# A change to a kernel

A Trainium2 kernel in raw Bass. Each change is traced through the code before it is run; then its result is given, and at the end why.

## The inputs

From the reference program:

~~~python
kernel_name = 'mk_seq_preln_d1_jaxref_r8_5037b3'
~~~

The reference program's inputs, by name, type and shape:

~~~text
L0_attn_x: float32 [8, 512, 128]
L0_attn_norm_w: float32 [128]
L0_attn_Wq: float32 [128, 128]
L0_attn_Wk: float32 [128, 128]
L0_attn_Wv: float32 [128, 128]
L0_attn_Wqf: float32 [8, 16]
L0_attn_Wkf: float32 [8, 16]
L0_attn_Wout: float32 [256, 128]
L0_ffn_gate_W: float32 [128, 8]
L0_ffn_mlp_W1: float32 [4, 128, 512]
L0_ffn_mlp_b1: float32 [4, 512]
L0_ffn_mlp_W2: float32 [4, 512, 128]
L0_ffn_mlp_b2: float32 [4, 128]
L0_ffn_kan_ln_g0: float32 [4, 128]
L0_ffn_kan_ln_b0: float32 [4, 128]
L0_ffn_kan_sl_W0: float32 [4, 1024, 256]
L0_ffn_kan_sl_b0: float32 [4, 256]
L0_ffn_kan_ln_g1: float32 [4, 256]
L0_ffn_kan_ln_b1: float32 [4, 256]
L0_ffn_kan_sl_W1: float32 [4, 2048, 128]
L0_ffn_kan_sl_b1: float32 [4, 128]
~~~

## The kernel

This version passes the check below. Parts that the changes do not touch are left out, as marked.

~~~python
from contextlib import ExitStack
import concourse.bass as bass
from concourse import mybir
ALU = mybir.AluOpType
ACT = mybir.ActivationFunctionType
AX = mybir.AxisListType
F32 = mybir.dt.float32
F16 = mybir.dt.float16
BF16 = mybir.dt.bfloat16
I32 = mybir.dt.int32
P = 128
B, T, D = 8, 512, 128
H, DH, FEAT = 16, 8, 16
NT = T // P
WIN = 64
WQ = P + WIN
HG = 4
# ... lines 18 to 21 left out
F, F2, G = 512, 256, 8
TS = 512
Q4 = TS // P
# ... lines 25 to 27 left out
RECS = 6
TOK = B * T
EARLY, EARLY_BATCHES = 2, 6
TILES = 20 + EARLY
PADS = E * TOK // TS
UNROLL = 12
TURNS = -(-TILES // UNROLL)
ENTRIES = UNROLL * TURNS + 4
# ... lines 36 to 47 left out
SLOTS = 3
# ... lines 49 to 87 left out
    for at, entry in enumerate(PROGRAM):
# ... lines 89 to 96 left out
def transformer_kernel(nc, x, norm_w, Wq, Wk, Wv, Wqf, Wkf, Wout, gate_W, mW1, mb1, mW2, mb2,
                       g0, b0, kW0, kb0, g1, b1, kW1, kb1, grid, out):
    with ExitStack() as ctx:
        def sb(name, shape, dt=F32):
            return ctx.enter_context(nc.sbuf_tensor(name, shape, dt))
        def sem(name):
            return ctx.enter_context(nc.semaphore(name))
# ... lines 104 to 182 left out
        recs = sb("recs", [P, 2, RECS, Q4, 2], I32)
# ... lines 184 to 190 left out
        k_bias0, k_bias1, m_bias = ([rows_at[r][:, at:at + n] for r in range(2)]
                                    for at, n in ((0, F2), (F2, D), (F2 + D, D)))
        kw = [space[0], space[1]]
        basis = [[space[5][:, TS * g:TS * (g + 1)] for g in range(G)],
# ... lines 195 to 202 left out
        k_res, m_res = (space[2][:, 2048 * z + 1024:2048 * (z + 1)].rearrange("p (a q d) -> p a q d", a=2, q=Q4)
# ... lines 204 to 208 left out
        ring = ctx.enter_context(nc.psum_tensor("ring", [P, SLOTS, 2, 512], F32))
        pv = ctx.enter_context(nc.psum_tensor("pv", [P, 2, 512], F32))
        m_banks = [ring[:, SLOTS - 1, bk, :] for bk in range(2)]
        hl_d = nc.dram_tensor("hl_d", [3, 2, P, T], F16, kind="Internal").ap()
        h2_d = nc.dram_tensor("h2_d", [TOK + TS, D], F32, kind="Internal").ap()
        n2_d = nc.dram_tensor("n2_d", [TOK + TS, D], F32, kind="Internal").ap()
        acc_d = nc.dram_tensor("acc_d", [TOK + TS, D], F32, kind="Internal").ap()
# ... lines 216 to 274 left out
        k_w0, k_w1, k_x, m_w1, m_w2 = ([sem(f"{name}_{u}") for u in range(2)] for name in (
            "k_w0", "k_w1", "k_x", "m_w1", "m_w2"))
        m_x = [sem(f"m_x_{u}") for u in range(MROWS)]
        m_rec, k_rec = ([sem(f"{name}_{u}") for u in range(RECS)] for name in ("m_rec", "k_rec"))
        k_xT, k_hT, k_st2, k_st, k_cf, k_zn, k_y, k_add, k_added = (
            sem(name) for name in ("k_xT", "k_hT", "k_st2", "k_st", "k_cf", "k_zn", "k_y", "k_add", "k_added"))
        k_sig, k_bas, k_mm = ([sem(f"{name}{z}") for z in range(2)] for name in ("k_sig", "k_bas", "k_mm"))
        k_zb = sem("k_zb")
        w_sum = [sem("m_w_sum"), sem("k_w_sum")]
        m_xT, m_xs, m_h, m_g, m_mm, m_y, m_add, m_added = (
# ... lines 285 to 290 stand in the diff
                                      for a in (acc_d, h2_d, n2_d))
        def slot(job):
            return ring[:, job % SLOTS]
        def fill_no(job):
            return job // SLOTS + 1
        def wait_filled(eng, job):
            eng.wait_ge(filled[job % SLOTS], fill_no(job))
        def wait_freed(eng, job):
            if job >= SLOTS:
                eng.wait_ge(freed[job % SLOTS], job // SLOTS)
# ... lines 301 to 306 left out
        def load_counts(eng):
            eng.wait_ge(table_ready, 1)
            return [eng.value_load(n_i[0:1, kind:kind + 1], min_val=0, max_val=TILES) for kind in range(3)]
        LEAD, LEAD_DMA, SLOTS_LEAD = 1, 16, 128
        def entry(row, kind, k):
            if isinstance(k, int) and k < EARLY:
                return tab_first[0:1, row, kind, k:k + 1]
            return tab_i[0:1, row, kind, bass.ds(k, 1)]
        TILE_LEAD = 6
        def tile_no(k, per=1, part=None, back=0):
            return k * per + ((TILE_LEAD - back) * per + (per if part is None else part))
        def tile_lead(eng, *sems):
            for s_, per in sems:
                eng.sem_inc(s_, TILE_LEAD * per)
        def use_no(buffers, i, u, per):
            return i * (UNROLL // buffers * per) + (u // buffers + 1) * per
        def stack_rows(first, n):
            return slice(SPREAD * first, SPREAD * (first + n - 1) + 1, SPREAD)
        def load_stack(eng, u, s):
            both = 0 if s != 1 else DH
            hi_again = 2 * DH if s != 1 else 0
            eng.dma_start(stack[u][s][stack_rows(both, 2 * DH), :], hl_d[s].rearrange("a (d h) t -> (a d) (h t)", d=DH)
                         ).then_inc(stack_loaded[u], 16)
            eng.dma_start(stack[u][s][stack_rows(hi_again, DH), :], hl_d[s, 0].rearrange("(d h) t -> d (h t)", d=DH)
                         ).then_inc(stack_loaded[u], 16)
        W_DMAS = 6
# ... lines 333 to 338 stand in the diff
            sp.sem_inc(rows_stored, LEAD_DMA)
            for u in range(2):
                sp.sem_inc(x1_stored[u], LEAD_DMA)
            sp.dma_start(xb[:], x_rows[0]).then_inc(x_loaded, 16)
            for k, w in enumerate((Wq, Wk, Wv)):
                sp.dma_start(w_raw[:, k, :], w).then_inc(w_loaded, 16)
# ... lines 345 to 350 left out
            with nc.allow_non_contiguous_dma(reason="a few hundred words"):
                for k, w in enumerate((g0, b0)):
                    sp.dma_start(kp_raw[:, :, k], w.rearrange("e p -> p e")).then_inc(kp_loaded, 16)
                for k, w in enumerate((g1, b1)):
# ... lines 355 to 360 left out
            sp.dma_start(grid_sb[:], grid.unsqueeze(0).to_broadcast([P, G])).then_inc(kp_loaded, 16)
# ... lines 362 to 386 left out
            sp.sem_inc(hl_stored, 32)
# ... lines 388 to 391 left out
            for rows in (h2_d, n2_d, acc_d):
                sp.dma_start(rows[0:TS].rearrange("(p t) d -> p (t d)", p=P), zero_rows).then_inc(pads_stored, 16)
# ... lines 394 to 403 left out
            def load_records(kind, i, u):
                k = i * UNROLL + u
                per = E2 * TOK // TS
                at = sp.value_load(entry(0, kind, k), min_val=kind * per, max_val=PADS)
                sp.wait_ge((m_added, k_added)[kind], tile_no(k, back=RECS))
                sp.dma_start(recs[:, kind, u % RECS].rearrange("p q w -> p (q w)"),
                             slot_d.rearrange("(n p q) w -> n p (q w)", p=P, q=Q4)[bass.ds(at, 1)].rearrange(
                                 "a p x -> (a p) x")).then_inc((m_rec, k_rec)[kind][u % RECS], 16)
            def load_mlp(i, u):
# ... lines 413 to 415 left out
                sp.wait_ge(m_g, tile_no(k, F // P, back=2))
                sp.dma_start(w[:, 0:F], mW1[e].rearrange("a p n -> (a p) n")).then_inc(m_w1[u % 2], 16)
                sp.dma_start(mprm[:, u % RECS], mp_d[e].rearrange("a p f -> (a p) f")).then_inc(m_w1[u % 2], 16)
                sp.wait_ge(m_y, tile_no(k, back=2))
                sp.dma_start(w[:, F:2 * F].rearrange("p (f n) -> p f n", f=F // P),
                             mW2[e].rearrange("a (f p) n -> (a p) f n", p=P)).then_inc(m_w2[u % 2], 16)
                sp.dma_start(m_bias[u % 2], mb2[e].to_broadcast([P, D])).then_inc(m_w2[u % 2], 16)
            def load_first(i, u):
# ... lines 424 to 426 left out
                sp.wait_ge(k_zn, tile_no(k, back=2))
                sp.dma_start(w[:, 0:2048].rearrange("p (g n) -> p g n", g=G),
                             kW0[e].rearrange("a (p g) n -> (a p) g n", g=G)).then_inc(k_w0[u % 2], 16)
                sp.dma_start(kprm[:, u % RECS], kp_d[e].rearrange("a p c -> (a p) c")).then_inc(k_w0[u % 2], 16)
                sp.dma_start(k_bias0[u % 2], kb0[e].to_broadcast([P, F2])).then_inc(k_w0[u % 2], 16)
            def load_second(i, u):
# ... lines 433 to 435 left out
                sp.wait_ge(k_y, tile_no(k, back=2))
                sp.dma_start(w[:, 2048:4096].rearrange("p (f x) -> p f x", f=2),
                             kW1[e].rearrange("a (f p g) n -> (a p) f (g n)", f=2, g=G)).then_inc(k_w1[u % 2], 16)
                sp.dma_start(k_bias1[u % 2], kb1[e].to_broadcast([P, D])).then_inc(k_w1[u % 2], 16)
            def batches():
                for s, n, j, b in PROGRAM:
                    p = b % 2
                    if s == "xload":
                        sp.wait_ge(xres_ready, batch_no(b, 1, 2))
                        sp.dma_start(xb[:], x_rows[(b + 2) % B]).then_inc(x_loaded, 16)
# ... lines 446 to 479 left out
            sp.wait_ge(rows_stored, LEAD_DMA + 32 * B)
            for u in range(2):
                sp.wait_ge(x1_stored[u], LEAD_DMA + 16 * (B // 2))
            sp.wait_ge(x_loaded, 16 * (B + 1))
            n_kind = load_counts(sp)
            sp.wait_ge(slots_stored, SLOTS_LEAD + 128 * B)
# ... lines 486 to 488 left out
            with sp.Fori(0, TURNS) as i:
                with sp.If(i * UNROLL < n_kind[2]):
                    for u in range(UNROLL):
                        k = i * UNROLL + u
                        with sp.If(k + 3 < n_kind[1]):
                            load_records(1, i, u + 3)
                        with sp.If(k + 2 < n_kind[0]):
                            load_mlp(i, u + 2)
                        with sp.If(k + 4 < n_kind[0]):
                            load_records(0, i, u + 4)
                        with sp.If(k + 1 < n_kind[1]):
# ... lines 500 to 508 stand in the diff
            def link(ins):
                count[0] += 1
                ins.then_inc(pool_chain, 1)
                pool.wait_ge(pool_chain, count[0])
            pool.memset(zero1[:], 0.0).then_inc(zero1_ready, 1)
            for k, value in enumerate((-0.5, LN_EPS, RMS_EPS, -1.0, 1.0)):
# ... lines 515 to 559 left out
            def normed():
                pool.sem_inc(pool_at, 1)
# ... lines 562 to 578 left out
            pool.iota(rec[:, :, 0, 0], [[P, NT]], base=TS, channel_multiplier=1)
            for row in range(2):
                pool.iota(tab_i[:, row], [[row * E2 * TOK // TS, 2], [1, ENTRIES]], base=-EARLY, channel_multiplier=0)
# ... lines 582 to 589 left out
            tile_lead(pool, (m_added, 1), (k_added, 1), (k_cf, 4))
            def gather(kind, i, u, rows=TS + TOK):
                source, rec_sem, xT_sem, x_sem, dst = ((h2_d, m_rec, m_xT, m_x, m_rows),
                                                       (n2_d, k_rec, k_xT, k_x, k_rows))[kind]
                n = len(x_sem)
                pool.wait_ge(rec_sem[u % RECS], use_no(RECS, i, u, 16))
                pool.wait_ge(xT_sem, tile_no(i * UNROLL + u, back=n))
                pool.sem_inc(pool_at, 1)
# ... lines 598 to 615 stand in the diff
                for c, (a, b_, op) in enumerate((
                        (zmv[:, :, 1], kconst[:], ALU.add), (zc[:, 0, :], half, ALU.pow),
                        (zmv[:, :, 0], zc[:, 1, :], ALU.mult), (zc[:, 2, :], minus, ALU.mult))):
                    pool.tensor_tensor(zc[:, c, :], a, b_, op).then_inc(k_cf, 1)
                    if c < 3:
                        pool.wait_ge(k_cf, tile_no(k, 4, c + 1))
# ... lines 622 to 624 left out
            def batches():
                for s, n, j, b in PROGRAM:
                    if s == "lin" and j in (0, 2, 4):
                        job = JOBS[(s, n, j, b)]
                        pool.wait_ge(freed[job % SLOTS], fill_no(job))
                        pool.sem_inc(pool_at, 1)
# ... lines 631 to 640 left out
                    if s == "residual":
                        pool.wait_ge(x1_stored[1 - b % 2], (b + 1) // 2 * 16 + LEAD_DMA)
                        pool.sem_inc(pool_at, 1)
                        residual(1 - b % 2)
                    if s == "coef2":
# ... lines 646 to 648 left out
                        pool.sem_inc(pool_at, 1)
# ... lines 650 to 656 left out
                    if s == "scatter":
                        pool.wait_ge(rec_ready, batch_no(b, 1, 1))
                        pool.sem_inc(pool_at, 1)
# ... lines 660 to 665 left out
            n_kind = load_counts(pool)
            pool.wait_ge(rows_stored, LEAD_DMA + 32 * B)
            for u in range(2):
                pool.wait_ge(x1_stored[u], LEAD_DMA + 16 * (B // 2))
# ... lines 670 to 676 left out
            with pool.Fori(0, TURNS) as i:
                with pool.If(i * UNROLL < n_kind[2]):
                    for u in range(UNROLL):
# ... lines 680 to 684 left out
                        with pool.If(k + 1 < n_kind[0]):
                            scatter_add(0, i, u + 1)
                        with pool.If(k + 4 < n_kind[0]):
                            gather(0, i, u + 4)
                        with pool.If(k + 1 < n_kind[0]):
                            end_of_add(0, i, u + 1)
# ... lines 691 to 697 stand in the diff
            zeros = zero1[:].to_broadcast([P, H * T // 2])
            act.wait_ge(zero1_ready, 1)
            act.activation(stack[0][2][:].bitcast(F32), zeros, ACT.Copy).then_inc(stack0_zeroed, 1)
            act.wait_ge(prep_mm, 1)
            act.activation(w_T[:], slot(0)[:, 0, 0:D], ACT.Copy).then_inc(act_prep, 1)
            act.wait_ge(prep_mm, 2)
            act.activation(w_u[:], slot(1)[:, 0, 0:D], ACT.Copy).then_inc(act_prep, 1)
            def front(s, bf, u, job):
                wait_filled(act, job)
                src = slot(job)
                if s == "hT":
                    act.activation(hT[:], src[:, 0, :], ACT.Copy).then_inc(freed[job % SLOTS], 1)
                if s in SPLIT:
                    if s == "q" and bf > 0:
                        act.wait_ge(hl_stored, bf * 32)
                    act.activation(hi[:, SPLIT.index(s), :], src[:, 0, :], ACT.Copy).then_inc(hi_ready, 1)
                if s == "v":
                    act.wait_ge(ones_column, 1)
                    act.activation(v_halves(vaug[:, u])[:, :, :, 0:DH], src[:, 0, :].rearrange(
# ... lines 717 to 728 left out
            def hidden(i, u, parts=range(F // P)):
                k = i * UNROLL + u
                act.wait_ge(m_w1[u % 2], use_no(2, i, u, 32))
                act.wait_ge(m_mm, tile_no(k, back=1))
                for f in parts:
                    act.wait_ge(m_h, tile_no(k, F // P, f + 1))
                    act.activation(gelu[:, f, :], m_banks[(f + 1) % 2], ACT.Gelu,
                                   bias=mprm[:, u % RECS, f:f + 1]).then_inc(m_g, 1)
            def sigmoids(z, i, u, steps):
                k = i * UNROLL + u
                if z == 0:
                    act.wait_ge(k_w0[u % 2], use_no(2, i, u, 48))
                    act.wait_ge(k_xT, tile_no(k))
                else:
                    act.wait_ge(k_hT, tile_no(k))
                for g in steps:
                    f = g // G
                    act.wait_ge(k_bas[z], tile_no(k, STEPS[z], g + 1 - SIGS))
                    prm = kprm[:, u % RECS]
                    if z == 0:
                        src, scale, bias = pv[:, 0, :], prm[:, 0:1], prm[:, 1 + g:2 + g]
                    else:
                        src, scale, bias = ring[:, 1, f, :], prm[:, 9 + f:10 + f], prm[:, 11 + g:12 + g]
                    act.activation(sig[z][:, g % SIGS, :], src, ACT.Sigmoid, bias=bias, scale=scale
                                   ).then_inc(k_sig[z], 1)
            def batches():
                for s, n, j, b in PROGRAM:
# ... lines 756 to 758 left out
                    if s == "mT":
# ... lines 760 to 764 left out
                        act.sem_inc(freed[job % SLOTS], 1)
                    if s == "lin":
# ... lines 767 to 770 left out
                        at = 1024 * (j - 1 if j else HG)
                        act.activation(Pb[:, n % 2, at:at + 1024].rearrange("p (k q) -> p k q", k=2),
                                       slot(job), ACT.Square, bias=1.0).then_inc(freed[job % SLOTS], 1)
# ... lines 774 to 798 left out
                    if s == "esig":
                        if n < 2:
                            sigmoids(0, 0, 0, range(4 * n, 4 * (n + 1)))
                        else:
                            sigmoids(0, 0, 1, range(G))
# ... lines 804 to 809 left out
            n_kind = load_counts(act)
            with act.Fori(0, TURNS) as i:
                with act.If(i * UNROLL < n_kind[2]):
                    for u in range(UNROLL):
                        k = i * UNROLL + u
                        with act.If(k + 1 < n_kind[0]):
                            hidden(i, u + 1)
                        with act.If(k < n_kind[1]):
# ... lines 818 to 823 stand in the diff
            def link(ins):
                count[0] += 1
                ins.then_inc(dve_chain, 1)
                dve.wait_ge(dve_chain, count[0])
            def norm_stats(bf):
                dve.wait_ge(x_loaded, bf * 16 + 16)
# ... lines 830 to 836 left out
            dve.sem_inc(y_out[0], LEAD)
# ... lines 838 to 844 left out
            dve.tensor_copy(qf_rep[:], qf_in[:].unsqueeze(1).to_broadcast([FEAT, H, DH]))
            dve.tensor_copy(kf_rep[:], kf_in[:].unsqueeze(1).to_broadcast([FEAT, H, DH]))
            dve.tensor_scalar(by_dim(w_n[:, 0, :]), by_head(w_raw[:, 0, :]), nw[:], DH ** -0.5, ALU.mult, ALU.mult)
            dve.tensor_scalar(by_dim(w_n[:, 1, :]), by_head(w_raw[:, 1, :]), nw[:], None, ALU.mult)
            dve.tensor_scalar(w_n[:, 2, :], w_raw[:, 2, :], nw[:], None, ALU.mult)
            dve.tensor_scalar(w_n[:, 3, :], w_raw[:, 0, :], nw[:], None, ALU.mult).then_inc(prep_dve, 1)
# ... lines 851 to 854 left out
            dve.tensor_tensor(by_dim(m_blk[:]), by_head(slot(0)[:, 1, 0:P]), by_head(block[:]), ALU.mult).then_inc(prep_dve, 1)
# ... lines 856 to 863 left out
            def front(s, bf, u, job):
# ... lines 865 to 870 left out
                dve.sem_inc(freed[job % SLOTS], 1)
# ... lines 872 to 874 left out
            dve.memset(pv[:], 0.0).then_inc(pv_zeroed, 1)
            dve.wait_ge(pads_ready, 1)
            pads = pad_rec.rearrange("p (s w) -> p s w", w=2)
            link(dve.tensor_scalar(pads[:, :, 0], pads[:, :, 0], TS - 1, None, ALU.bitwise_and))
            dve.tensor_scalar(pads[:, :, 1], pads[:, :, 0], 0.0, None, ALU.mult).then_inc(pads_ready, 1)
# ... lines 880 to 882 left out
            link(dve.tensor_scalar(tile_idx4[:], tab_i[:, 0], -float(Q4), None, ALU.mult))
            dve.wait_ge(kp_loaded, 16 * 7)
            for e in range(E2):
                dve.tensor_copy(kp_all[:, e, 0:1], kp_raw[:, e, 0:1])
                dve.tensor_copy(kp_all[:, e, 9:11], kp_raw[:, e, 2:4])
                for dst, src in ((1, 1), (11, 4), (19, 5)):
                    last = dve.scalar_tensor_tensor(kp_all[:, e, dst:dst + G], grid_sb[:], -1.0,
                                                    kp_raw[:, e, src:src + 1].to_broadcast([P, G]),
                                                    ALU.mult, ALU.add)
            last.then_inc(kp_ready, 1)
            for m in range(2):
                band_rows(1, m).then_inc(stack1_zeroed, 1)
            ROUTE = 19
            step = [0]
            def chain(ins, b, wait=True):
                step[0] += 1
# ... lines 899 to 905 stand in the diff
                k = i * UNROLL + u
# ... lines 907 to 928 stand in the diff
                    dve.wait_ge(k_sig[z], tile_no(k, STEPS[z], g + 1))
                    if g == 0:
                        dve.wait_ge(k_mm[z], tile_no(k, back=1))
                    s_ = sig[z][:, g % SIGS, :]
                    dve.scalar_tensor_tensor(basis[z][g], s_, -1.0, s_, ALU.add, ALU.mult).then_inc(k_bas[z], 1)
            def hidden_stats(i, u):
                k = i * UNROLL + u
                dve.wait_ge(k_w0[u % 2], use_no(2, i, u, 48))
                dve.wait_ge(k_mm[0], tile_no(k))
                dve.scalar_tensor_tensor(zn, ring[:, 0].rearrange("p k (q f) -> p (k q) f", f=F2), -4.0,
                                         k_bias0[u % 2].unsqueeze(1).to_broadcast([P, Q4, F2]), ALU.mult, ALU.add
                                         ).then_inc(k_zb, 1)
                dve.wait_ge(k_zb, tile_no(k))
                for q in range(Q4):
                    last = dve.bn_stats(zst[:, q, :], zn[:, q, :])
                last.then_inc(k_st2, 1)
                dve.wait_ge(k_st2, tile_no(k))
                dve.tensor_copy(spacer[:], zst[:, 0, 0:1])
                for q in range(Q4):
                    last = dve.bn_aggr(zmv[:, q, :], zst[:, q, :])
                last.then_inc(k_st, 1)
            def hidden_norm(i, u):
                k = i * UNROLL + u
                dve.wait_ge(k_cf, tile_no(k, 4))
                for q in range(Q4):
                    last = dve.tensor_scalar(zn[:, q, :], zn[:, q, :], zc[:, 1, q:q + 1], zc[:, 3, q:q + 1],
                                             ALU.mult, ALU.add)
                last.then_inc(k_zn, 1)
            def first_tiles():
                count_, full, rank_, pick, start, part = (first_e[:, x] for x in (0, 1, 2, slice(3, 5), 5, slice(6, 8)))
                index, any_, expert, blocks = (first_v[:, x] for x in range(4))
# ... lines 960 to 985 left out
            def batches():
                for s, n, j, b in PROGRAM:
# ... lines 988 to 1002 left out
                    if s == "pv" and n % 4 == 1:
                        dve.wait_ge(pv_done, batch_no(b, 8, LEAD + n + 1))
                        dve.tensor_copy(y_sb[:, 0, :], pv[:, 0, :]).then_inc(y_out[0], 1)
# ... lines 1006 to 1030 left out
                    if s == "out":
# ... lines 1032 to 1037 left out
                        dve.sem_inc(freed[job % SLOTS], 1)
# ... lines 1039 to 1132 left out
            shape = [1, E2 - 1, ENTRIES]
            for kind in range(2):
                last = dve.tensor_tensor(grid3[:, 0, kind], tile_idx[:, 0, kind].unsqueeze(1).to_broadcast(shape),
                                         tab_e[:, 5, kind, 0:E2 - 1].unsqueeze(2).to_broadcast(shape), ALU.is_ge)
            link(last)
            for row in range(2):
                for kind in range(2):
                    last = dve.tensor_tensor(grid3[:, 1 + row, kind], grid3[:, 0, kind],
                                             tab_e[:, 6 + row, kind, 0:E2 - 1].unsqueeze(2).to_broadcast(shape),
                                             ALU.mult)
# ... lines 1143 to 1150 left out
            for kind in range(2):
                dve.tensor_scalar(sums[:, 0, kind], sums[:, 2, kind], shift[:, kind, 0:1],
                                  float((kind + 1) * E2 * TOK // TS - 1), ALU.add, ALU.min)
            link(dve.tensor_tensor(sums[:, 1], sums[:, 3], tab_e[:, 3, :, 0:1].to_broadcast([1, 2, ENTRIES]), ALU.add))
            dve.tensor_copy(tab_i[:, 0], sums[:, 0])
            link(dve.tensor_scalar(sums[:, 2], sums[:, 1], float(Q4), 0.0, ALU.min, ALU.max))
            dve.tensor_scalar(tab_i[:, 1], tab_i[:, 0], (TOK // TS).bit_length() - 1, None, ALU.logical_shift_right)
            dve.tensor_copy(tab_i[:, 2], sums[:, 2])
            link(dve.tensor_scalar(tab_e[:, 5, :, E2 - 1:E2], tab_e[:, 5, :, E2 - 1:E2], float(EARLY), None, ALU.add))
            dve.tensor_copy(n_i[:, 0:2].unsqueeze(2), tab_e[:, 5, :, E2 - 1:E2])
# ... lines 1161 to 1172 stand in the diff
                        k = i * UNROLL + u
                        with dve.If(k < n_kind[1]):
                            basis_functions(1, i, u)
                        with dve.If(k + 2 < n_kind[0]):
                            copy_rows(i, u + 2)
# ... lines 1178 to 1190 stand in the diff
            pe.wait_ge(rows_ready, 1)
            for m in range(2):
                for at, width in ((0, T // FINE * FINE), (T // FINE * FINE, T % FINE)):
                    n = max(width // FINE, 1)
                    pe.matmul(pv[:, m, at:at + width].rearrange("p (n c) -> p n c", n=n), place_fine[:],
                              fine[:, m, 0:width // n].unsqueeze(1).to_broadcast([FINE, n, width // n]),
                              start=(at == 0), stop=True, skip_group_check=True)
                for at, width in ((0, T // FAR * FAR), (T // FAR * FAR, T % FAR)):
                    n = max(width // FAR, 1)
                    mm = pe.matmul(pv[:, m, at:at + width].rearrange("p (n c) -> p n c", n=n), place_coarse[:],
                                   coarse[:, m, 0:width // n].unsqueeze(1).to_broadcast([COARSE, n, width // n]),
                                   start=False, stop=True, skip_group_check=True)
            mm.then_inc(band_mm, 1)
# ... lines 1204 to 1209 left out
            pe.matmul(slot(1)[:, 0, 0:D], w_T[:], m_blk[:], start=True, stop=True).then_inc(prep_mm, 1)
            pe.wait_ge(act_prep, 2)
            def front(s, bf, job, hT_job):
# ... lines 1213 to 1217 left out
                dst = slot(job)
                if s == "hT":
                    for t in range(NT):
                        mm = pe.transpose(dst[:, 0, P * t:P * (t + 1)], hn[:, t, :], identf[:])
                if s in SPLIT:
                    w = {"q": w_n[:, 0, :], "k": w_n[:, 1, :], "u": w_u[:]}[s]
                    mm = pe.matmul(dst[:, 0, :], w, hT[:], start=True, stop=True)
                if s == "v":
                    for t in range(NT):
                        mm = pe.matmul(dst[:, 0, P * t:P * (t + 1)], hT[:, P * t:P * (t + 1)], w_n[:, 2, :],
                                       start=True, stop=True)
                mm.then_inc(filled[job % SLOTS], 1)
            for s in FRONT:
# ... lines 1231 to 1237 stand in the diff
                n = len(x_sem)
                pe.wait_ge(x_sem[u % n], use_no(n, i, u, 64))
                pe.wait_ge(*((m_g, tile_no(k, F // P, back=1)) if kind == 0 else (k_sig[0], tile_no(k, G, back=1))))
                for q in range(Q4):
                    mm = pe.transpose((m_banks[0], pv[:, 0, :])[kind][:, P * q:P * (q + 1)], rows[:, u % n, q, :], identf[:])
                mm.then_inc(xT_sem, 1)
            def load_blocks(kind, k):
                return pe.value_load(entry(2, kind, k), min_val=0, max_val=Q4)
            def for_blocks(blocks, products, done):
                with pe.If(blocks > 3):
                    products(3)
                with pe.If(blocks > 2):
                    products(2)
                products(0)
                products(1).then_inc(done, 1)
            def mlp_first(i, u, blocks, parts=range(F // P)):
                k = i * UNROLL + u
                pe.wait_ge(m_w1[u % 2], use_no(2, i, u, 32))
                pe.wait_ge(m_xs, tile_no(k))
                pe.wait_ge(m_y, tile_no(k, back=1))
                half = TS // 2
                def products(f, at):
                    if f > 1:
                        pe.wait_ge(m_g, tile_no(k, F // P, f - 1))
                    return pe.matmul(m_banks[(f + 1) % 2][:, at:at + half], mw[u % 2][:, P * f:P * (f + 1)],
                                     mxs[:, at:at + half], start=True, stop=True)
# ... lines 1264 to 1266 left out
                for f in parts:
                    products(f, 0).then_inc(m_h, 1)
            def mlp_second(i, u, blocks):
                k = i * UNROLL + u
                pe.wait_ge(m_w2[u % 2], use_no(2, i, u, 32))
                pe.wait_ge(m_g, tile_no(k, F // P, F // P - 1))
                def products(q):
                    for f in range(F // P):
                        pe.wait_ge(m_g, tile_no(k, F // P, f + 1))
                        mm = pe.matmul(m_banks[1][:, P * q:P * (q + 1)], gelu[:, f, P * q:P * (q + 1)],
                                       mw[u % 2][:, F + D * f:F + D * (f + 1)], start=(f == 0),
                                       stop=(f == F // P - 1), skip_group_check=True)
                    return mm
                for_blocks(blocks, products, m_mm)
            def first_begin(i, u):
                k = i * UNROLL + u
                pe.wait_ge(k_w0[u % 2], use_no(2, i, u, 48))
                pe.wait_ge(k_zb, tile_no(k, back=1))
            def first_products(i, u, q, steps=range(G)):
                k = i * UNROLL + u
                for g in steps:
                    pe.wait_ge(k_bas[0], tile_no(k, G, g + 1))
                    mm = pe.matmul(ring[:, 0, q // 2, F2 * (q % 2):F2 * (q % 2 + 1)],
                                   basis[0][g][:, P * q:P * (q + 1)], kw[u % 2][:, F2 * g:F2 * (g + 1)],
                                   start=(g == 0), stop=(g == G - 1), skip_group_check=True)
                return mm
            def kan_first(i, u):
                k = i * UNROLL + u
                blocks = load_blocks(1, k)
                first_begin(i, u)
                def products(q):
                    return first_products(i, u, q)
                for_blocks(blocks, products, k_mm[0])
            def hidden_transposed(i, u):
# ... lines 1301 to 1306 stand in the diff
                mm.then_inc(k_hT, 1)
            def kan_second(i, u):
                k = i * UNROLL + u
                blocks = load_blocks(1, k)
                pe.wait_ge(k_w1[u % 2], use_no(2, i, u, 32))
                pe.wait_ge(k_y, tile_no(k, back=1))
# ... lines 1313 to 1323 stand in the diff
                    sq, sk, su = (stack[p][m][:].rearrange("r (h t) -> r h t", h=H) for m in range(3))
                    if s in FRONT:
                        front(s, b + 1, JOBS[(s, n, 0, b)], JOBS[("hT", 0, 0, b)])
                    if s == "begin":
                        if b < 2:
                            pe.wait_ge(ones_loaded[p], 16)
                        pe.wait_ge(stack_loaded[p], (b // 2 + 1) * STACK_DMAS)
                    if s == "max":
# ... lines 1332 to 1334 left out
                        for bk in range(2):
                            for jj in range(HG):
                                h = HG * (2 * n + bk) + jj
                                for half in range(2):
                                    q0 = P * c + WIN * half
                                    k0 = max(q0 - WIN, 0)
                                    mm = pe.matmul(slot(job)[WIN * half:WIN * (half + 1), bk, P * jj:P * (jj + 1)],
                                                   sq[:, h, q0:q0 + WIN], sk[:, h, k0:k0 + P], start=True, stop=True)
                        mm.then_inc(filled[job % SLOTS], 1)
                    if s == "mT":
# ... lines 1345 to 1348 left out
                        for c in range(NT):
                            mm = pe.transpose(slot(job)[0:H, 0, P * c:P * (c + 1)], maxima[:, c, :], identf[:])
                        mm.then_inc(filled[job % SLOTS], 1)
                    if s == "lin":
                        job = JOBS[(s, n, j, b)]
                        wait_freed(pe, job)
                        parts = ([(hd, 2, hd // 2, 2 * P * (hd % 2)) for hd in range(HG)] if j == 0 else
                                 [(j - 1, 0, 0, 0), (j - 1, 1, 1, 0), (j - 1, 3, 1, T - P)])
                        for hd, c, bk, o in parts:
                            w = T - P * c
                            mm = pe.matmul(slot(job)[:, bk, o:o + w], sk[:, head(n, hd), P * c:P * (c + 1)],
                                           su[:, head(n, hd), P * c:T], start=True, stop=True)
                        mm.then_inc(filled[job % SLOTS], 1)
                    if s == "win":
# ... lines 1363 to 1368 left out
                        for bk in range(2):
                            for jj in range(2):
                                h = head(n, 2 * bk + jj)
                                mm = pe.matmul(slot(job)[:, bk, WQ * jj:WQ * jj + wq],
                                               sk[:, h, P * c:P * (c + 1)],
                                               sq[:, h, P * c:P * c + wq], start=True, stop=True)
                        mm.then_inc(filled[job % SLOTS], 1)
                    if s == "pv":
# ... lines 1377 to 1385 left out
                        for c in range(NT):
                            if n < NHG:
                                w = T - P * c
                                src = (Pb[:, n % 2, 4 * 1024:5 * 1024] if c == 2 else
                                       Pb[:, n % 2, 0:4 * 1024]).rearrange("p (j q) -> p j q", j=HG)
                                o = (0, T, 0, 1024 - P)[c]
                            else:
                                w = WQ if c < NT - 1 else P
                                src = Pb[:, n % 2, 768 * c:768 * (c + 1)].rearrange("p (j q) -> p j q", j=HG)
                                o = 0
                            for j in range(HG):
                                mm = pe.matmul(pv[32 * j:32 * (j + 1), n // 2 % 2, P * c:P * c + w],
# ... lines 1398 to 1400 left out
                        mm.then_inc(pv_done, 1)
# ... lines 1402 to 1413 left out
                    if s == "efirst" and n == 3:
                        pe.wait_ge(freed[0], LAST_JOB // SLOTS + 1)
                        pe.wait_ge(first_ready, 1)
                        blocks = load_blocks(1, 0)
# ... lines 1418 to 1420 left out
                    if s == "efirst" and n == 2:
                        blocks = load_blocks(1, 0)
# ... lines 1423 to 1428 left out
                    if s == "efirst" and n == 1:
                        first_products(0, 0, 1).then_inc(k_mm[0], 1)
                    if s == "esecond":
                        mlp_second(0, 0, m_blocks)
                    if s == "ytr":
                        job = JOBS[(s, n, 0, b)]
                        wait_freed(pe, job)
                        for bk in range(2):
                            pe.wait_ge(y_out[bk], batch_no(b, 2, LEAD + n + 1))
                            for t in range(NT):
                                mm = pe.transpose(slot(job)[:, bk, P * t:P * (t + 1)],
                                                  y_sb[:, bk, P * t:P * (t + 1)], identf[:])
                        mm.then_inc(filled[job % SLOTS], 1)
                    if s == "ycT":
# ... lines 1443 to 1446 left out
                        for kind in range(2):
                            for t in range(NT):
                                mm = pe.transpose(slot(job)[:, kind, P * t:P * (t + 1)], ycat[:, t, kind, :],
                                                  identf[:])
                        mm.then_inc(filled[job % SLOTS], 1)
                    if s == "out":
# ... lines 1453 to 1456 left out
                        for t in range(NT):
                            for kind in range(2):
                                mm = pe.matmul(slot(job)[:, 0, P * t:P * (t + 1)], ycT[:, kind, P * t:P * (t + 1)],
                                               wout[:, kind, :], start=(kind == 0), stop=(kind == 1))
                        mm.then_inc(filled[job % SLOTS], 1)
                    if s == "h2T":
# ... lines 1463 to 1465 left out
                        for t in range(NT):
                            mm = pe.transpose(slot(job)[:, 0, P * t:P * (t + 1)], h2[:, t, :], identf[:])
                        mm.then_inc(filled[job % SLOTS], 1)
                    if s == "logit":
# ... lines 1470 to 1473 left out
                        for t in range(NT):
                            mm = pe.matmul(slot(job)[:, 0, 8 * t:8 * (t + 1)], h2T[:, P * t:P * (t + 1)], gate[:],
                                           start=True, stop=True)
                        mm.then_inc(filled[job % SLOTS], 1)
                    if s == "rank":
# ... lines 1479 to 1481 left out
                        for t in range(NT):
                            for t2 in range(t + 1):
                                mm = pe.matmul(slot(job)[:, 0, E * t:E * (t + 1)], upper[:] if t2 == t else ones_bf[:],
                                               sel[:, t2, :], start=(t2 == 0), stop=(t2 == t))
                        mm.then_inc(filled[job % SLOTS], 1)
                    if s == "total":
                        job = JOBS[(s, n, 0, b)]
                        wait_freed(pe, job)
                        for t in range(NT):
                            mm = pe.matmul(slot(job)[:, 0, 0:E], ones_bf[:], sel[:, t, :], start=(t == 0),
                                           stop=(t == NT - 1))
                        mm.then_inc(filled[job % SLOTS], 1)
# ... lines 1494 to 1532 left out
        args.append(nc.dram_tensor(name, a.shape, mybir.dt.from_np(a.dtype), kind="ExternalInput").ap())
# ... lines 1534 to 1538 left out
~~~

## The check

Each version is built for the chip and then run in the instruction-level simulator with its race detector on. The run must end, and the outputs must be finite and agree with the reference within bounds. A version can fail by a data race, a semaphore race, a deadlock, NaN or inf, wrong values, a read of memory that it has not written, or a refusal by the build. The simulator fills memory that was never written with NaN and refuses most reads of bytes that still belong to an earlier tile.

## Change 1, to the kernel above

~~~diff
--- before.py
+++ after.py
@@ -285,6 +285,7 @@
             sem(name) for name in ("m_xT", "m_xs", "m_h", "m_g", "m_mm", "m_y", "m_add", "m_added"))
         pool_at = sem("pool_at")
         all_added = sem("all_added")
+        k_three, k_three_y = sem("k_three"), sem("k_three_y")
         copied = sem("copied")
         x_rows = x.rearrange("b (t p) d -> b p t d", p=P)
         out_rows, h2_rows, n2_rows = (a[TS:].rearrange("(b t p) d -> b p t d", b=B, p=P)
@@ -333,6 +334,10 @@
         STACK_DMAS = 16 * 7
         PAD_DMAS = 16 * 6
         blk = ctx.enter_context(nc.Block())
+        def copy_half(eng, m):
+            eng.wait_ge(all_added, 2 * TURNS * UNROLL + 1)
+            eng.dma_start(out[B // 2 * m:B // 2 * (m + 1)].rearrange("b t d -> (b t) d"),
+                          acc_d[TS + B * T // 2 * m:TS + B * T // 2 * (m + 1)]).then_inc(copied, 16)
         @blk.sync
         def _(sp):
             sp.sem_inc(mrow_loaded, LEAD_DMA)
@@ -500,9 +505,13 @@
                             load_second(i, u + 1)
                         with sp.If(k + 2 < n_kind[1]):
                             load_first(i, u + 2)
-            sp.wait_ge(all_added, 1)
-            sp.dma_start(out.rearrange("b t d -> (b t) d"), acc_d[TS:]).then_inc(copied, 16)
-            sp.wait_ge(copied, 16)
+            with sp.Fori(0, TURNS * UNROLL) as k:
+                with sp.If(k >= n_kind[1]):
+                    sp.sem_inc(all_added, 1)
+                with sp.If(k + 1 >= n_kind[0]):
+                    sp.sem_inc(all_added, 1)
+            copy_half(sp, 0)
+            sp.wait_ge(copied, 32)
         @blk.gpsimd
         def _(pool):
             count = [0]
@@ -598,18 +607,28 @@
                 for q in range(Q4):
                     pool.indirect_dma_start(dst[:, u % n, q, :], None, source[0:rows], bass.IndirectOffsetOnAxis(
                         ap=recs[:, kind, u % RECS, q, 0:1], axis=0)).then_inc(x_sem[u % n], 16)
+            def scatter_block(kind, u, q):
+                src, add_sem = ((m_res, m_add), (k_res, k_add))[kind]
+                pool.indirect_dma_start(acc_d, bass.IndirectOffsetOnAxis(ap=recs[:, kind, u % RECS, q, 0:1], axis=0),
+                                        src[:, u % 2, q, :], None, compute_op=ALU.add).then_inc(add_sem, 16)
             def scatter_add(kind, i, u):
-                y_sem, add_sem, added, src = ((m_y, m_add, m_added, m_res), (k_y, k_add, k_added, k_res))[kind]
-                k = i * UNROLL + u
-                pool.wait_ge(y_sem, tile_no(k))
-                pool.sem_inc(pool_at, 1)
-                for q in range(Q4):
-                    pool.indirect_dma_start(acc_d, bass.IndirectOffsetOnAxis(ap=recs[:, kind, u % RECS, q, 0:1], axis=0),
-                                            src[:, u % 2, q, :], None, compute_op=ALU.add).then_inc(add_sem, 16)
+                k = i * UNROLL + u
+                if kind == 0:
+                    pool.wait_ge(m_y, tile_no(k))
+                    pool.sem_inc(pool_at, 1)
+                    for q in range(Q4):
+                        scatter_block(0, u, q)
+                if kind == 1:
+                    for ready, blocks in ((k_three_y, range(1, Q4)), (k_y, (0,))):
+                        pool.wait_ge(ready, tile_no(k))
+                        pool.sem_inc(pool_at, 1)
+                        for q in blocks:
+                            scatter_block(1, u, q)
             def end_of_add(kind, i, u):
                 add_sem, added = ((m_add, m_added), (k_add, k_added))[kind]
                 pool.wait_ge(add_sem, (i * UNROLL + u) * 64 + 64)
                 pool.sem_inc(added, 1)
+                pool.sem_inc(all_added, 1)
             def hidden_coefficients(i, u):
                 k = i * UNROLL + u
                 pool.wait_ge(k_st, tile_no(k))
@@ -691,7 +710,6 @@
                         with pool.If(k < n_kind[1]):
                             scatter_add(1, i, u)
                             end_of_add(1, i, u)
-            pool.sem_inc(all_added, 1)
         @blk.scalar
         def _(act):
             act.sem_inc(y_out[1], LEAD)
@@ -818,6 +836,7 @@
                             sigmoids(1, i, u, range(2 * G))
                         with act.If(k + 2 < n_kind[1]):
                             sigmoids(0, i, u + 2, range(G))
+            copy_half(act, 1)
         @blk.vector
         def _(dve):
             count = [0]
@@ -899,7 +918,7 @@
                 ins.then_inc(route_chain, 1)
                 if wait:
                     dve.wait_ge(route_chain, batch_no(b, ROUTE, step[0]))
-            tile_lead(dve, (m_xs, 1), (m_y, 1), (k_y, 1), (w_sum[0], 1), (w_sum[1], 1), (k_zb, 1), (k_st2, 1), (k_st, 1), (k_zn, 1), (k_bas[0], G),
+            tile_lead(dve, (m_xs, 1), (m_y, 1), (k_y, 1), (w_sum[0], 1), (w_sum[1], 2), (k_three_y, 1), (k_zb, 1), (k_st2, 1), (k_st, 1), (k_zn, 1), (k_bas[0], G),
                       (k_bas[1], 2 * G))
             weight = recs[:].bitcast(F32)
             def copy_rows(i, u):
@@ -907,22 +926,34 @@
                 dve.wait_ge(m_xT, tile_no(k))
                 dve.wait_ge(m_h, tile_no(k, F // P, back=1))
                 dve.tensor_copy(mxs, m_banks[0]).then_inc(m_xs, 1)
-            def weighted(kind, i, u):
-                k = i * UNROLL + u
-                rec_sem, added, mm_sem, dst, y_sem, y, bias, bias_sem = (
-                    (m_rec, m_added, m_mm, m_res, m_y, m_banks[1], m_bias, m_w2),
-                    (k_rec, k_added, k_mm[1], k_res, k_y, pv[:, 1, :], k_bias1, k_w1))[kind]
-                dve.wait_ge(rec_sem[u % RECS], use_no(RECS, i, u, 16))
-                dve.wait_ge(bias_sem[u % 2], use_no(2, i, u, 32))
-                dve.wait_ge(added, tile_no(k, back=2))
-                dve.wait_ge(mm_sem, tile_no(k))
+            def weighted(i, u):
+                k = i * UNROLL + u
+                dve.wait_ge(m_rec[u % RECS], use_no(RECS, i, u, 16))
+                dve.wait_ge(m_w2[u % 2], use_no(2, i, u, 32))
+                dve.wait_ge(m_added, tile_no(k, back=2))
+                dve.wait_ge(m_mm, tile_no(k))
                 full = [P, Q4, D]
-                dve.scalar_tensor_tensor(dst[:, u % 2], y.rearrange("p (q d) -> p q d", d=D), (1.0, -4.0)[kind],
-                                         bias[u % 2].unsqueeze(1).to_broadcast(full), ALU.mult, ALU.add
-                                         ).then_inc(w_sum[kind], 1)
-                dve.wait_ge(w_sum[kind], tile_no(k))
-                dve.tensor_tensor(dst[:, u % 2], dst[:, u % 2], weight[:, kind, u % RECS, :, 1:2].to_broadcast(full),
-                                  ALU.mult).then_inc(y_sem, 1)
+                dve.tensor_tensor(m_res[:, u % 2], m_banks[1].rearrange("p (q d) -> p q d", d=D),
+                                  m_bias[u % 2].unsqueeze(1).to_broadcast(full), ALU.add).then_inc(w_sum[0], 1)
+                dve.wait_ge(w_sum[0], tile_no(k))
+                dve.tensor_tensor(m_res[:, u % 2], m_res[:, u % 2], weight[:, 0, u % RECS, :, 1:2].to_broadcast(full),
+                                  ALU.mult).then_inc(m_y, 1)
+            def weighted_blocks(i, u):
+                k = i * UNROLL + u
+                dve.wait_ge(k_rec[u % RECS], use_no(RECS, i, u, 16))
+                dve.wait_ge(k_w1[u % 2], use_no(2, i, u, 32))
+                dve.wait_ge(k_added, tile_no(k, back=2))
+                for m, (y, at, n, products, parts) in enumerate((
+                        (pv[:, 1, P:], 1, Q4 - 1, k_three, k_three_y), (ring[:, 1, 0, 0:P], 0, 1, k_mm[1], k_y))):
+                    shape = [P, n, D]
+                    part = k_res[:, u % 2, at:at + n]
+                    dve.wait_ge(products, tile_no(k))
+                    dve.scalar_tensor_tensor(part, y.rearrange("p (q d) -> p q d", d=D), -4.0,
+                                             k_bias1[u % 2].unsqueeze(1).to_broadcast(shape), ALU.mult, ALU.add
+                                             ).then_inc(w_sum[1], 1)
+                    dve.wait_ge(w_sum[1], tile_no(k, 2, m + 1))
+                    dve.tensor_tensor(part, part, weight[:, 1, u % RECS, at:at + n, 1:2].to_broadcast(shape),
+                                      ALU.mult).then_inc(parts, 1)
             def basis_functions(z, i, u, steps=None):
                 k = i * UNROLL + u
                 for g in steps or range(STEPS[z]):
@@ -1161,12 +1192,13 @@
             dve.tensor_copy(tab_i[:, :, :, 0:EARLY], tab_first[:])
             link(dve.tensor_tensor(n_i[:, 2:3], tab_e[:, 5, 0, E2 - 1:E2], tab_e[:, 5, 1, E2 - 1:E2], ALU.max))
             dve.sem_inc(table_ready, 1)
-            n_kind = load_counts(dve)
-            basis_functions(0, 0, 1)
             hidden_stats(0, 0)
             copy_rows(0, 1)
-            weighted(0, 0, 0)
+            weighted(0, 0)
+            basis_functions(0, 0, 1, range(G // 2))
             hidden_norm(0, 0)
+            basis_functions(0, 0, 1, range(G // 2, G))
+            n_kind = load_counts(dve)
             with dve.Fori(0, TURNS) as i:
                 with dve.If(i * UNROLL < n_kind[2]):
                     for u in range(UNROLL):
@@ -1178,13 +1210,13 @@
                         with dve.If(k + 1 < n_kind[1]):
                             hidden_stats(i, u + 1)
                         with dve.If(k + 1 < n_kind[0]):
-                            weighted(0, i, u + 1)
+                            weighted(i, u + 1)
                         with dve.If(k + 2 < n_kind[1]):
                             basis_functions(0, i, u + 2)
                         with dve.If(k + 1 < n_kind[1]):
                             hidden_norm(i, u + 1)
                         with dve.If(k < n_kind[1]):
-                            weighted(1, i, u)
+                            weighted_blocks(i, u)
         @blk.tensor
         def _(pe):
             pe.sem_inc(pv_done, LEAD)
@@ -1231,7 +1263,7 @@
                 front(s, 0, FRONT.index(s), FRONT.index("hT"))
             pe.wait_ge(pv_zeroed, 1)
             pe.wait_ge(wout_loaded, 32)
-            tile_lead(pe, (m_xT, 1), (m_h, F // P), (m_mm, 1), (k_xT, 1), (k_hT, 1), (k_mm[0], 1), (k_mm[1], 1))
+            tile_lead(pe, (m_xT, 1), (m_h, F // P), (m_mm, 1), (k_xT, 1), (k_hT, 1), (k_mm[0], 1), (k_mm[1], 1), (k_three, 1))
             def rows_transposed(kind, i, u):
                 k = i * UNROLL + u
                 x_sem, rows, xT_sem = ((m_x, m_rows, m_xT), (k_x, k_rows, k_xT))[kind]
@@ -1301,6 +1333,7 @@
                 k = i * UNROLL + u
                 pe.wait_ge(k_zn, tile_no(k))
                 pe.wait_ge(k_sig[1], tile_no(k, 2 * G, back=1))
+                pe.wait_ge(k_y, tile_no(k, back=1))
                 for f in range(2):
                     for q in range(Q4):
                         mm = pe.transpose(ring[:, 1, f, P * q:P * (q + 1)], zn[:, q, P * f:P * (f + 1)], identf[:])
@@ -1313,11 +1346,17 @@
                 def products(q):
                     for g in range(2 * G):
                         pe.wait_ge(k_bas[1], tile_no(k, 2 * G, g + 1))
-                        mm = pe.matmul(pv[:, 1, P * q:P * (q + 1)], basis[1][g][:, P * q:P * (q + 1)],
+                        mm = pe.matmul(pv[:, 1, P * q:P * (q + 1)] if q else ring[:, 1, 0, 0:P],
+                                       basis[1][g][:, P * q:P * (q + 1)],
                                        kw[u % 2][:, 2048 + D * g:2048 + D * (g + 1)], start=(g == 0),
                                        stop=(g == 2 * G - 1), skip_group_check=True)
                     return mm
-                for_blocks(blocks, products, k_mm[1])
+                with pe.If(blocks > 3):
+                    products(3)
+                with pe.If(blocks > 2):
+                    products(2)
+                products(1).then_inc(k_three, 1)
+                products(0).then_inc(k_mm[1], 1)
             def batches():
                 for s, n, j, b in PROGRAM:
                     p = b % 2
~~~

### Trace

1. The diff in order.
   - New semaphores `k_three`, `k_three_y`.
   - `copy_half` moves half of `acc_d` to `out`, after `all_added` reaches `2 * TURNS * UNROLL + 1`.
   - SP gains a counting loop, copies half 0 and waits for `copied` 32.
   - Pool: `scatter_block`; the kind 1 scatter is split into q 1..3 and q 0; `end_of_add` increments `all_added`; the final increment goes.
   - ACT issues half 1.
   - DVE: leads changed; `weighted` handles kind 0 only; `weighted_blocks` reads `pv[:, 1, P:]` and `ring[:, 1, 0, 0:P]`; the prologue is reordered and `load_counts` moves later.
   - PE: lead for `k_three`; `hidden_transposed` waits for `k_y`; q 0 of the second product goes to `ring` slot 1, bank 0; `for_blocks` is written out there.

2. Does `all_added` reach its target, and only when everything is done? TILES = 20 + 2 = 22, UNROLL = 12, TURNS = 2, so the target is 2·24+1 = 49. Kind 1 on Pool gives n1 increments. SP gives 24 − n1 under `k >= n_kind[1]`. For kind 0 the Pool loop gives n0 − 1 under `k + 1 < n_kind[0]`. SP gives k = n0−1..23, which is 25 − n0. The printed sum is 24 + 24 = 48. Tile 0 of kind 0 must end outside the loop, among left-out lines before it. One `end_of_add(0, 0, 0)` makes 49. The passing code needs that call as well: `weighted` for tile 2 waits for `m_added` to reach tile 0's value. Example with n0 = 10, n1 = 15: Pool 15+10, SP 9+15, total 49.

3. Can different increments satisfy the waits early? The threshold equals the sum of all increments, from SP and Pool, so none can be missing. Each Pool increment follows `pool.wait_ge(add_sem, ... * 64 + 64)`, hence the landed scatter DMAs. Both copy engines wait for the same full total. The initial rows of `acc_d` reach ACT through Pool's waits on `rows_stored` and `x1_stored`, which precede its loop. This closes.

4. The halves. m = 0 takes `out[0:4]` and `acc_d[512:2560]`; m = 1 takes `out[4:8]` and `acc_d[2560:4608]`. 2048 rows each, disjoint, and the tensor has 4096+512 = 4608 rows. The Trainium skill's DMA page lets ACT issue plain copies by HWDGE. `copied` gets 16 from each and SP waits for 32, the full sum, so partial completions from two queues cannot satisfy it.

5. Lead arithmetic. `w_sum[1]` has per 2: lead 12, waits `2k + 12 + m + 1`. For k = 0 these are 13 and 14, for k = 5 they are 23 and 24, for k = 21 they are 55 and 56. Two increments per tile match. `k_three` (PE) and `k_three_y` (DVE) have lead 6 and one increment per tile; `tile_no(0)` = 7. `k_y` keeps lead 6. `k_add` still takes 3·16 + 16 = 64 per tile.

6. Does q 0 overwrite hT while ACT still reads it? Slot 1 bank 0 holds hT for f = 0. `products(1)` always runs and waits through `k_bas[1]` value for g = 15. DVE increments `k_bas[1]` only after the corresponding `k_sig[1]`, which ACT increments when its read finishes. `products(0)` comes after it, so all 16 sigmoid reads have ended. No bank collision arises there.

7. Who protects the q 0 result? The next printed writer is `hidden_transposed`, with the new `pe.wait_ge(k_y, tile_no(k, back=1))`. For k = 1 that is 7, tile 0's final `k_y`, incremented after DVE has read the ring bank. DVE's wait for `k_mm[1]` puts that read after the product. While DVE reads `pv` bank 1, PE writes another bank; the next writes to `pv` bank 1 wait for `k_y` back=1 in `kan_second`.

8. Accumulation bits. In `pv` bank 1 the groups 3, 2, 1 run one after the other, each opening with `start=(g == 0)`. By the Trainium skill's PSUM page clearing bits leaves completed data intact. Group 0 is alone in its bank. `products(0)` and `products(1)` run for every block count. Blocks 2 and 3 may be skipped as before; `pv` was zeroed and used earlier, so those bytes are not NaN from unwritten memory.

9. Completion of `k_three`. PE matmuls finish in program order, per the TensorE page, so the increment on group 1 covers groups 2 and 3. `k_mm[1]` on group 0 comes last, so reuse of `basis[1]` is still safe. `k_y` is the later of the two outputs, so SP's reload of `kw` and `k_bias1` behind `k_y` back=2 stays safe.

10. `weighted_blocks` operands: `pv[:, 1, P:]` is 384 columns, three blocks of D = 128; the ring part is one block. Each has one PSUM input, with SBUF bias and output, legal on VectorE. The product reads `part` after a `w_sum[1]` wait, closing the same-engine hazard that the VectorE page warns about. Parts 1..3 and 0 of `k_res` are disjoint, and the rewrite waits for `k_added` back=2. Kind 0 with scale 1.0 replaced by an add gives the same value.

11. Pool's split scatter: `k_three_y` protects blocks 1..3, `k_y` block 0. `end_of_add(1, i, u)` waits for all four before later adds. No overlap with another tile's add is introduced. The extra `pool_at` increment has no printed waiter.

12. Does the new `k_y` wait close a cycle? DVE's `weighted_blocks(k)` needs `kan_second(k)`. If PE issued `hidden_transposed(k+1)` before `kan_second(k)`, it would hang. Their loop order is left out. DVE's printed order, `basis_functions(1, k)` first and the sum last, fits hT(k) and then the second product within one trip; nothing printed shows a cycle.

13. Prologue order: tile 1's basis now follows `weighted(0, 0)`. ACT's `sigmoids(0, 0, 1, range(G))` waits for `k_bas[0]` at g+1−SIGS. If SIGS < 8 and this step preceded `hidden(0, 0)` on ACT, `weighted` could starve. SIGS and PROGRAM are left out, so this stays open. `range(4)` then `range(4, 8)` covers all G steps; the g = 0 wait on `k_mm[0]` remains. Pool's coefficients for tile 0 need only `k_st`, so `hidden_norm(0, 0)` between the halves is reachable. `load_counts` comes after `table_ready` is raised and before its first use.

14. No printed line yields a certain fault. The riskiest access is q 0 in `ring[:, 1, 0, 0:P]`, closed by the `k_bas[1]` waits before it and the `k_y` wait after it. The residual risk is a hang from unseen PE or ACT order. The forecast is a pass.

Verdict before the run: it passes the check (chance of passing: 78 in 100).

### Result

The version passed the check. It also gave the right result on a Trainium2 chip.

## Why change 1 passed

A near version failed with a data race:

~~~text
PsumBankConflict: PSUM bank conflict (core 0): DVE READ(pv) and the earlier PE WRITE(pv) both use PSUM bank 7, partitions 0-31, and nothing orders them: the earlier instruction is PE instruction #3823 and engine DVE is only synchronized with PE instructions through #3812.
Prior Instruction I-17510 :  PE Matmult wait:S[k_bas1]>=R[PE_tmp_17507] out=[dt.float32@pv_set+512:[[1024, 128], [1, 128]]] in=[dt.float32@stack00_set+3456:[[4096, 128], [1, 128]], dt.float32@Pb_set+8704:[[10240, 128], [1, 128]]] start_tensor_calc=False stop_tensor_calc=False tile_size=(128, 128) tile_position=(0, 0) 
[cut]
~~~

From that version to this one (the hunks that bear on the fault; 4 others are left out):

~~~diff
--- before.py
+++ after.py
@@ -941,17 +941,16 @@
             def weighted_blocks(i, u):
                 k = i * UNROLL + u
-                y = pv[:, 1, :].rearrange("p (q d) -> p q d", d=D)
                 dve.wait_ge(k_rec[u % RECS], use_no(RECS, i, u, 16))
                 dve.wait_ge(k_w1[u % 2], use_no(2, i, u, 32))
                 dve.wait_ge(k_added, tile_no(k, back=2))
-                for m, (at, n, products, parts) in enumerate((
-                        (2, 2, k_part[0], k_part_y[0]), (0, 1, k_part[1], k_part_y[1]), (1, 1, k_mm[1], k_y))):
+                for m, (y, at, n, products, parts) in enumerate((
+                        (pv[:, 1, P:], 1, Q4 - 1, k_three, k_three_y), (ring[:, 1, 0, 0:P], 0, 1, k_mm[1], k_y))):
                     shape = [P, n, D]
                     part = k_res[:, u % 2, at:at + n]
                     dve.wait_ge(products, tile_no(k))
-                    dve.scalar_tensor_tensor(part, y[:, at:at + n], -4.0,
+                    dve.scalar_tensor_tensor(part, y.rearrange("p (q d) -> p q d", d=D), -4.0,
                                              k_bias1[u % 2].unsqueeze(1).to_broadcast(shape), ALU.mult, ALU.add
                                              ).then_inc(w_sum[1], 1)
-                    dve.wait_ge(w_sum[1], tile_no(k, 3, m + 1))
+                    dve.wait_ge(w_sum[1], tile_no(k, 2, m + 1))
                     dve.tensor_tensor(part, part, weight[:, 1, u % RECS, at:at + n, 1:2].to_broadcast(shape),
                                       ALU.mult).then_inc(parts, 1)
@@ -1335,4 +1334,5 @@
                 pe.wait_ge(k_zn, tile_no(k))
                 pe.wait_ge(k_sig[1], tile_no(k, 2 * G, back=1))
+                pe.wait_ge(k_y, tile_no(k, back=1))
                 for f in range(2):
                     for q in range(Q4):
@@ -1347,11 +1347,15 @@
                     for g in range(2 * G):
                         pe.wait_ge(k_bas[1], tile_no(k, 2 * G, g + 1))
-                        mm = pe.matmul(pv[:, 1, P * q:P * (q + 1)], basis[1][g][:, P * q:P * (q + 1)],
+                        mm = pe.matmul(pv[:, 1, P * q:P * (q + 1)] if q else ring[:, 1, 0, 0:P],
+                                       basis[1][g][:, P * q:P * (q + 1)],
                                        kw[u % 2][:, 2048 + D * g:2048 + D * (g + 1)], start=(g == 0),
                                        stop=(g == 2 * G - 1), skip_group_check=True)
-                        if g == 0 and q < 2:
-                            mm.then_inc(k_part[q], 1)
                     return mm
-                for_blocks(blocks, products, k_mm[1])
+                with pe.If(blocks > 3):
+                    products(3)
+                with pe.If(blocks > 2):
+                    products(2)
+                products(1).then_inc(k_three, 1)
+                products(0).then_inc(k_mm[1], 1)
             def batches():
                 for s, n, j, b in PROGRAM:
~~~

The easiest place to break is `pv` bank 1, which DVE now begins to read before PE has finished the tile. In this version `products(3)`, `products(2)` and `products(1).then_inc(k_three, 1)` are the only second-product writes to that bank. Only q 0 remains, and it goes to `ring[:, 1, 0, 0:P]`. Matmuls complete in program order (TensorE page), so `k_three` covers every write to `pv` bank 1. The bank is written again only after the wait for `k_y`.

The near version kept q 0 in `pv[:, 1, ...]` and raised `k_part[0]` at `g == 0` of q 0. DVE then read blocks 2 and 3 while PE ran the remaining q 0 steps. The message fits: the PE write is `pv_set+512` with 128 columns, which is q 0 of bank 1, with start and stop both False, and DVE was synchronized only through #3812, before #3823. Disjoint columns do not help. The PSUM page's rule is that two engines may not access one bank and quadrant at once.

The moved block shares its bank with hT. The `k_bas[1]` waits place the write after ACT's reads. The added `pe.wait_ge(k_y, tile_no(k, back=1))` keeps the next transposes behind DVE's read of q 0.

The trace in hindsight. The forecast was right. Steps 6, 7 and 9 decided it: hT is consumed before q 0 lands, DVE and PE use different banks while they overlap, and `k_three` covers groups 3, 2 and 1. Recounted: 24 + 24 + 1 = 49 for `all_added`, also 25 + 24 for the example; `w_sum[1]` waits 13 and 14, 23 and 24, 55 and 56; `k_y` back=1 gives 7 at k = 1. Step 2 inferred the unprinted `end_of_add(0, 0, 0)`. Steps 12 and 13 left open PE's loop order and ACT's prologue order with SIGS; the pass settles that neither hangs in this program.

To carry over. When a reader is released before a PSUM tile is complete, check by bank and quadrant, not by column, that every matmul still to be issued writes another bank or quadrant, or waits for the reader. Then check that the bank taken over has its old readers finished before the write and its next writer waiting for the new reader.
